# Overlapping the expert-mixing matmuls of one batch group with the FFN tail of the previous group

A Trainium2 kernel in raw Bass, reviewed for correctness before it was run.

## The reference

~~~python
import numpy as np
import jax
import jax.numpy as jnp
def _softmax(x, axis=-1):
    return jax.nn.softmax(x, axis=axis)
def _gelu(x):
    return jax.nn.gelu(x, approximate=True)
def _silu(x):
    return jax.nn.silu(x)
def _sigmoid(x):
    return jax.nn.sigmoid(x)
def _layernorm(x, axis=-1, eps=1e-05):
    m = jnp.mean(x, axis=axis, keepdims=True)
    v = jnp.var(x, axis=axis, keepdims=True)
    return (x - m) / jnp.sqrt(v + eps)
def _scatter_add(tgt, idx, src, axis=0):
    return tgt.at[idx].add(src)
def _segment_sum(src, seg, n):
    return jax.ops.segment_sum(src, seg, n)
kernel_name = 'mk_adaln_d1_jaxref_r8_09df8c'
def setup_inputs(seed: int=0):
    np.random.seed(seed)
    _w = jnp.asarray
    def _L0_attn_setup():
        import jax, jax.numpy as jnp
        import numpy as np
        D_MODEL = 128
        N_HEADS = 16
        LATENT_HEADS = 8
        LATENT_DIM = 64
        N_LATENTS = 64
        WINDOW = 32
        HEAD_DIM = D_MODEL // N_HEADS
        LAT_HD = LATENT_DIM // LATENT_HEADS
        B, S = (2, 512)
        def _pool_to_latents(x):
            Bx, Sx, C = x.shape
            chunk = max(1, Sx // N_LATENTS)
            return x.reshape(Bx, N_LATENTS, chunk, C).mean(axis=2)
        def _local_window_attn(Q, K, V):
            Bx, H, Sx, D = Q.shape
            W = WINDOW
            nb = Sx // W
            Qb = Q.reshape(Bx, H, nb, W, D)
            Kp = jnp.pad(K, ((0, 0), (0, 0), (W, 0), (0, 0))).reshape(Bx, H, nb + 1, W, D)
            Vp = jnp.pad(V, ((0, 0), (0, 0), (W, 0), (0, 0))).reshape(Bx, H, nb + 1, W, D)
            Kw = jnp.concatenate([Kp[:, :, :-1], Kp[:, :, 1:]], axis=3)
            Vw = jnp.concatenate([Vp[:, :, :-1], Vp[:, :, 1:]], axis=3)
            i = jnp.arange(W)[:, None]
            j = jnp.arange(2 * W)[None, :]
            base = (j > i) & (j <= i + W)
            blk0 = (jnp.arange(nb) > 0)[:, None, None] | (j >= W)[None, :, :]
            mask = base[None, :, :] & blk0
            sc = jnp.einsum('bhnid,bhnjd->bhnij', Qb, Kw) / np.sqrt(D).astype(np.float32)
            sc = jnp.where(mask[None, None], sc, -jnp.inf)
            p = jax.nn.softmax(sc, axis=-1)
            out = jnp.einsum('bhnij,bhnjd->bhnid', p, Vw)
            return out.reshape(Bx, H, Sx, D)
        key = jax.random.key(seed)
        ks = jax.random.split(key, 11)
        std = 0.02
        w = lambda k, shp: jax.random.normal(k, shp, jnp.float32) * std
        return {'x': jax.random.normal(ks[0], (B, S, D_MODEL), jnp.float32), 'wq': w(ks[1], (D_MODEL, D_MODEL)), 'wk': w(ks[2], (D_MODEL, D_MODEL)), 'wv': w(ks[3], (D_MODEL, D_MODEL)), 'wgq': w(ks[4], (D_MODEL, LATENT_DIM)), 'wgk': w(ks[5], (D_MODEL, LATENT_DIM)), 'wgv': w(ks[6], (D_MODEL, LATENT_DIM)), 'r_out_w': w(ks[7], (LATENT_DIM, D_MODEL)), 'gate_local_w': w(ks[8], (N_HEADS, HEAD_DIM)), 'gate_remote_w': w(ks[9], (N_HEADS, HEAD_DIM)), 'w_out': w(ks[10], (D_MODEL, D_MODEL))}
    _L0_attn_in = _L0_attn_setup()
    def _L0_ffn_setup():
        import jax, jax.numpy as jnp
        import numpy as np
        B, S, H, F, E = (8, 256, 128, 512, 8)
        INIT_LAMBDA = 0.2
        key = jax.random.key(seed)
        ks = jax.random.split(key, 12)
        std = 0.02
        return {'hidden_states': jax.random.normal(ks[0], (B, S, H), jnp.float32), 'gate_w1': jax.random.normal(ks[1], (H, H), jnp.float32) * 0.01, 'gate_b1': jnp.zeros((H,), jnp.float32), 'gate_w2': jax.random.normal(ks[2], (E, H), jnp.float32) * 0.01, 'gate_b2': jnp.full((E,), INIT_LAMBDA, jnp.float32), 'W1': jax.random.normal(ks[3], (F, H), jnp.float32) * std, 'b1': jax.random.normal(ks[4], (F,), jnp.float32) * std, 'W2': jax.random.normal(ks[5], (H, F), jnp.float32) * std, 'b2': jax.random.normal(ks[6], (H,), jnp.float32) * std, 'TW1': jax.random.normal(ks[7], (E, F, H), jnp.float32) * std, 'Tb1': jax.random.normal(ks[8], (E, F), jnp.float32) * std, 'TW2': jax.random.normal(ks[9], (E, H, F), jnp.float32) * std, 'Tb2': jax.random.normal(ks[10], (E, H), jnp.float32) * std}
    _L0_ffn_in = _L0_ffn_setup()
    _L0_c = _w((lambda *s: np.random.randn(*s).astype(np.float32) * 0.05)(32, 128))
    _L0_wmod = _w((lambda *s: np.random.randn(*s).astype(np.float32) * 0.05)(128, 6 * 128) * 128 ** (-0.5))
    _d = {'L0_attn_x': _L0_attn_in['x'], 'L0_attn_wq': _L0_attn_in['wq'], 'L0_attn_wk': _L0_attn_in['wk'], 'L0_attn_wv': _L0_attn_in['wv'], 'L0_attn_wgq': _L0_attn_in['wgq'], 'L0_attn_wgk': _L0_attn_in['wgk'], 'L0_attn_wgv': _L0_attn_in['wgv'], 'L0_attn_r_out_w': _L0_attn_in['r_out_w'], 'L0_attn_gate_local_w': _L0_attn_in['gate_local_w'], 'L0_attn_gate_remote_w': _L0_attn_in['gate_remote_w'], 'L0_attn_w_out': _L0_attn_in['w_out'], 'L0_ffn_gate_w1': _L0_ffn_in['gate_w1'], 'L0_ffn_gate_b1': _L0_ffn_in['gate_b1'], 'L0_ffn_gate_w2': _L0_ffn_in['gate_w2'], 'L0_ffn_gate_b2': _L0_ffn_in['gate_b2'], 'L0_ffn_W1': _L0_ffn_in['W1'], 'L0_ffn_b1': _L0_ffn_in['b1'], 'L0_ffn_W2': _L0_ffn_in['W2'], 'L0_ffn_b2': _L0_ffn_in['b2'], 'L0_ffn_TW1': _L0_ffn_in['TW1'], 'L0_ffn_Tb1': _L0_ffn_in['Tb1'], 'L0_ffn_TW2': _L0_ffn_in['TW2'], 'L0_ffn_Tb2': _L0_ffn_in['Tb2'], 'L0_c': _L0_c, 'L0_wmod': _L0_wmod}
    _x0 = _d['L0_attn_x']
    _d['L0_attn_x'] = jax.random.normal(jax.random.fold_in(jax.random.key(seed), 1), (32, 256, 128), dtype=_x0.dtype)
    del _x0
    return _d
def reference(L0_attn_x, L0_attn_wq, L0_attn_wk, L0_attn_wv, L0_attn_wgq, L0_attn_wgk, L0_attn_wgv, L0_attn_r_out_w, L0_attn_gate_local_w, L0_attn_gate_remote_w, L0_attn_w_out, L0_ffn_gate_w1, L0_ffn_gate_b1, L0_ffn_gate_w2, L0_ffn_gate_b2, L0_ffn_W1, L0_ffn_b1, L0_ffn_W2, L0_ffn_b2, L0_ffn_TW1, L0_ffn_Tb1, L0_ffn_TW2, L0_ffn_Tb2, L0_c, L0_wmod):
    def _L0_attn_ref(x, wq, wk, wv, wgq, wgk, wgv, r_out_w, gate_local_w, gate_remote_w, w_out):
        import jax, jax.numpy as jnp
        import numpy as np
        D_MODEL = 128
        N_HEADS = 16
        LATENT_HEADS = 8
        LATENT_DIM = 64
        N_LATENTS = 64
        WINDOW = 32
        HEAD_DIM = D_MODEL // N_HEADS
        LAT_HD = LATENT_DIM // LATENT_HEADS
        B, S = (2, 512)
        def _pool_to_latents(x):
            Bx, Sx, C = x.shape
            chunk = max(1, Sx // N_LATENTS)
            return x.reshape(Bx, N_LATENTS, chunk, C).mean(axis=2)
        def _local_window_attn(Q, K, V):
            Bx, H, Sx, D = Q.shape
            W = WINDOW
            nb = Sx // W
            Qb = Q.reshape(Bx, H, nb, W, D)
            Kp = jnp.pad(K, ((0, 0), (0, 0), (W, 0), (0, 0))).reshape(Bx, H, nb + 1, W, D)
            Vp = jnp.pad(V, ((0, 0), (0, 0), (W, 0), (0, 0))).reshape(Bx, H, nb + 1, W, D)
            Kw = jnp.concatenate([Kp[:, :, :-1], Kp[:, :, 1:]], axis=3)
            Vw = jnp.concatenate([Vp[:, :, :-1], Vp[:, :, 1:]], axis=3)
            i = jnp.arange(W)[:, None]
            j = jnp.arange(2 * W)[None, :]
            base = (j > i) & (j <= i + W)
            blk0 = (jnp.arange(nb) > 0)[:, None, None] | (j >= W)[None, :, :]
            mask = base[None, :, :] & blk0
            sc = jnp.einsum('bhnid,bhnjd->bhnij', Qb, Kw) / np.sqrt(D).astype(np.float32)
            sc = jnp.where(mask[None, None], sc, -jnp.inf)
            p = jax.nn.softmax(sc, axis=-1)
            out = jnp.einsum('bhnij,bhnjd->bhnid', p, Vw)
            return out.reshape(Bx, H, Sx, D)
        Bx, Sx, _ = x.shape
        chunk = max(1, Sx // N_LATENTS)
        Q = (x @ wq).reshape(Bx, Sx, N_HEADS, HEAD_DIM).transpose(0, 2, 1, 3)
        K = (x @ wk).reshape(Bx, Sx, N_HEADS, HEAD_DIM).transpose(0, 2, 1, 3)
        V = (x @ wv).reshape(Bx, Sx, N_HEADS, HEAD_DIM).transpose(0, 2, 1, 3)
        local = _local_window_attn(Q, K, V)
        GQ = (x @ wgq).reshape(Bx, Sx, LATENT_HEADS, LAT_HD).transpose(0, 2, 1, 3)
        GK = _pool_to_latents(x @ wgk).reshape(Bx, N_LATENTS, LATENT_HEADS, LAT_HD).transpose(0, 2, 1, 3)
        GV = _pool_to_latents(x @ wgv).reshape(Bx, N_LATENTS, LATENT_HEADS, LAT_HD).transpose(0, 2, 1, 3)
        lsc = jnp.einsum('bhsd,bhnd->bhsn', GQ, GK) / np.sqrt(LAT_HD).astype(np.float32)
        lmask = jnp.arange(N_LATENTS)[None, :] <= (jnp.arange(Sx) // chunk)[:, None]
        lsc = jnp.where(lmask[None, None], lsc, -jnp.inf)
        lp = jax.nn.softmax(lsc, axis=-1)
        rem = jnp.einsum('bhsn,bhnd->bhsd', lp, GV)
        rem = rem.transpose(0, 2, 1, 3).reshape(Bx, Sx, LATENT_DIM) @ r_out_w
        rem = rem.reshape(Bx, Sx, N_HEADS, HEAD_DIM).transpose(0, 2, 1, 3)
        gl = jax.nn.sigmoid(jnp.einsum('bhsd,hd->bhs', Q, gate_local_w))[..., None]
        gr = jax.nn.sigmoid(jnp.einsum('bhsd,hd->bhs', Q, gate_remote_w))[..., None]
        out = gl * local + gr * rem
        out = out.transpose(0, 2, 1, 3).reshape(Bx, Sx, D_MODEL)
        return out @ w_out
    def _L0_ffn_ref(hidden_states, gate_w1, gate_b1, gate_w2, gate_b2, W1, b1, W2, b2, TW1, Tb1, TW2, Tb2):
        import jax, jax.numpy as jnp
        import numpy as np
        B, S, H, F, E = (8, 256, 128, 512, 8)
        INIT_LAMBDA = 0.2
        x = hidden_states
        h = jax.nn.relu(jnp.einsum('bsh,oh->bso', x, gate_w1) + gate_b1)
        g = jnp.einsum('bso,eo->bse', h, gate_w2) + gate_b2
        g = g.mean(axis=1)
        mW1 = W1 + jnp.einsum('be,efh->bfh', g, TW1)
        mb1 = b1 + g @ Tb1
        mW2 = W2 + jnp.einsum('be,ehf->bhf', g, TW2)
        mb2 = b2 + g @ Tb2
        u = jax.nn.gelu(jnp.einsum('bsh,bfh->bsf', x, mW1) + mb1[:, None, :])
        out = jnp.einsum('bsf,bhf->bsh', u, mW2) + mb2[:, None, :]
        return out
    x = L0_attn_x
    mod = (_silu(L0_c) @ L0_wmod).reshape(L0_c.shape[0], 6, 1, -1)
    sa, ca, ga, sb, cb, gb = (mod[:, 0], mod[:, 1], mod[:, 2], mod[:, 3], mod[:, 4], mod[:, 5])
    ga = (2 * (ga >= 0) - 1) * jnp.maximum(jnp.abs(ga), 0.25)
    gb = (2 * (gb >= 0) - 1) * jnp.maximum(jnp.abs(gb), 0.25)
    h = _layernorm(x, axis=-1) * (1 + ca) + sa
    x = x + ga * _L0_attn_ref(h, L0_attn_wq, L0_attn_wk, L0_attn_wv, L0_attn_wgq, L0_attn_wgk, L0_attn_wgv, L0_attn_r_out_w, L0_attn_gate_local_w, L0_attn_gate_remote_w, L0_attn_w_out)
    h = _layernorm(x, axis=-1) * (1 + cb) + sb
    x = x + gb * _L0_ffn_ref(h, L0_ffn_gate_w1, L0_ffn_gate_b1, L0_ffn_gate_w2, L0_ffn_gate_b2, L0_ffn_W1, L0_ffn_b1, L0_ffn_W2, L0_ffn_b2, L0_ffn_TW1, L0_ffn_Tb1, L0_ffn_TW2, L0_ffn_Tb2)
    return x
_drawn_inputs = setup_inputs
def setup_inputs(seed=0):
    import zlib
    import numpy as np
    out = dict(_drawn_inputs(seed))
    spreads = {'L0_ffn_gate_b1': (0.0, 0.8), 'L0_ffn_gate_b2': (0.20000000298023224, 0.6)}
    factors = {'L0_attn_wq': 8.0,
     'L0_attn_wk': 8.0,
     'L0_attn_wv': 8.0,
     'L0_attn_wgq': 8.0,
     'L0_attn_wgk': 8.0,
     'L0_attn_wgv': 8.0,
     'L0_attn_r_out_w': 8.0,
     'L0_attn_gate_local_w': 8.0,
     'L0_attn_gate_remote_w': 8.0,
     'L0_attn_w_out': 8.0,
     'L0_ffn_gate_w1': 8.0,
     'L0_ffn_gate_w2': 8.0,
     'L0_ffn_W1': 3.666,
     'L0_ffn_b1': 8.0,
     'L0_ffn_W2': 3.603,
     'L0_ffn_b2': 28.388,
     'L0_ffn_TW1': 6.364,
     'L0_ffn_Tb1': 8.0,
     'L0_ffn_TW2': 6.353,
     'L0_ffn_Tb2': 8.0,
     'L0_c': 2.987,
     'L0_wmod': 2.968}
    for name, (base, spread) in spreads.items():
        noise = np.random.default_rng([zlib.crc32(name.encode()), seed]).standard_normal(out[name].shape)
        drawn = base * np.exp(spread * noise) if base else spread * noise
        out[name] = jnp.asarray(drawn.astype(out[name].dtype))
    for name, factor in factors.items():
        out[name] = (out[name] * factor).astype(out[name].dtype)
    return out
~~~

## The kernel before

This version passed the check below.

Parts that the change does not touch are left out, as marked.

~~~python
from contextlib import ExitStack
import numpy as np
import concourse.bass as bass
from concourse import mybir
F32 = mybir.dt.float32
ALU = mybir.AluOpType
ACT = mybir.ActivationFunctionType
AX = mybir.AxisListType
P = 128
D = 128
H, HD = 16, 8
LH = 8
W = 32
NL = 64
E = 8
HALF = 2 * W
BIG = 1e30
def adaln_block(nc, ins, out):
    x_d = ins["L0_attn_x"]
    B, S, _ = x_d.shape
    F = ins["L0_ffn_W1"].shape[0]
    T = S // P
    NB = S // W
    BT = P // W
    POOL = S // NL
    G = H // 4
    LG = LH // 4
    J = P // E
    GB = 8
    NG = B // GB
    FC = F // P
    KW = S + W
    SCALE = float(HD) ** -0.5
    N_KBD = 16 * G
    N_VBD = 16 * 4
    with ExitStack() as ctx:
        def sb(name, shape, dt=F32):
            return ctx.enter_context(nc.sbuf_tensor(name, shape, dt))
        def sem(name):
            return ctx.enter_context(nc.semaphore(name))
        SB = [ctx.enter_context(nc.psum_tensor(f"SB{k}", [P, 512], F32)) for k in range(4)]
        WB = [ctx.enter_context(nc.psum_tensor(f"WB{k}", [P, 512], F32)) for k in range(4)]
# ... lines 43 to 53 left out
        PT = sb("PT", [P, G * 2 * S + 2 * P])
# ... lines 55 to 80 left out
        GA = sb("GA", [P, B * D])
# ... lines 82 to 90 left out
        QT = [sb(f"QT{k}", [P, S]) for k in range(2)]
        K_ch = sb("K_ch", [P, S])
        KM = sb("KM", [P, 4, S])
        bd_scale = sb("bd_scale", [P, 4])
        KBD = sb("KBD", [P, H, KW])
        mask_rows = sb("mask_rows", [P, KW])
        GQT, GKT = sb("GQT", [P, S]), sb("GKT", [NL, NL])
        GKBD = sb("GKBD", [P, LH, NL])
        V_rows = sb("V_rows", [P, T, D])
        VBD = sb("VBD", [P, NB, 4, HD * G])
        GVBD = sb("GVBD", [P, 2, LG, W])
        mx, lmx = sb("mx", [P, 4, 8]), sb("lmx", [P, T, LH])
        PlA, PlB = sb("PlA", [P, 1, LH * W]), sb("PlB", [P, 2, LH * W])
        PL = sb("PL", [P, LG, S + P])
# ... lines 105 to 147 left out
        stored = [sem(f"stored{k}") for k in range(2)]
        def bc(ap, shape, *axes):
            for a in axes:
                ap = ap.unsqueeze(a)
# ... lines 152 to 173 left out
        PT_BANKS = SB
        ga_dram = nc.dram_tensor("ga_rows", (B, D), F32, kind="Internal").ap()
        v_dram = nc.dram_tensor("v_rows", (S, 4, HD * G), F32, kind="Internal").ap()
# ... lines 177 to 194 left out
        N_MOD, N_ATTN, N_W, N_TW = 16 * len(mod_w), 16 * len(attn_w), 16 * len(rest_w), 16 * 2 * E
        @block.sync
        def _(sp):
            def load_x(b):
                sp.dma_start(x_all[:, bass.ds(b * S, S)].rearrange("p (t d) -> p t d", t=T),
                             x_d[bass.ds(b, 1)].rearrange("b (t p) d -> p (b t) d", p=P)).then_inc(x_loaded, 16)
            def load(weights, loaded):
                for dst, src in weights:
                    sp.dma_start(dst[:] if not isinstance(dst, bass.AP) else dst, src).then_inc(loaded, 16)
            load_x(0)
            load(mod_w, mod_loaded)
# ... lines 206 to 238 left out
            with sp.Fori(0, NG) as g:
                for j in range(GB):
                    sp.wait_ge(o_ready, g * GB + (j + 1))
                    sp.dma_start(out[bass.ds(g * GB + j, 1)].rearrange("b (t p) d -> p (b t) d", p=P),
                                 o_sb[j % 2][:].rearrange("p (t d) -> p t d", t=T)).then_inc(stored[j % 2], 16)
            for k in range(2):
                sp.wait_ge(stored[k], 16 * B // 2)
        @block.gpsimd
        def _(pool):
            nc.gpsimd.memset(ident[:], 0.0).then_inc(mask_ready, 1)
            pool.wait_ge(mask_ready, 1)
            nc.gpsimd.affine_select(out=ident[:], in_=ident[:], compare_op=ALU.not_equal, fill=1.0, base=0,
# ... lines 251 to 255 left out
            def inv_std(b, aggr, mv, ve, eps, rstd, rstd_s):
                pool.wait_ge(aggr, T * (b + 1))
                nc.gpsimd.tensor_tensor(ve[:], mv[:, :, 1], eps_row[:], ALU.add).then_inc(eps, 1)
                pool.wait_ge(eps, b + 1)
                nc.gpsimd.tensor_tensor(rstd[:], ve[:], minus_half[:], ALU.pow).then_inc(rstd_s, 1)
            def step(it):
# ... lines 262 to 270 left out
                if has(it, 1):
                    b = it - 1
                    pool.wait_ge(gq_ready, 2 * (b + 1))
                    nc.gpsimd.tensor_tensor(GKBD[0:NL], bc(GKT[:], [NL, LH, NL], 1),
                                            bc(head[0:NL, 0:LH], [NL, LH, NL], 2), ALU.mult).then_inc(gkbd_ready, 1)
                if has(it, 3):
                    b = it - 3
                    pool.wait_ge(yga_ready, b + 1)
                    xb = x_all[:, bass.ds(b * S, S)]
                    nc.gpsimd.tensor_tensor(xb, xb, y_ga[:], ALU.add).then_inc(x1_ready, 1)
                if has(it, 2):
                    b = it - 2
                    pool.wait_ge(ag_ready, b + 1)
                    pool.wait_ge(remg_ready, b + 1)
                    at_least(pool, y_done, b)
                    nc.gpsimd.tensor_tensor(attT[:], a_gated[:], rem_g[:], ALU.add).then_inc(att_ready, 1)
            def after(it):
                if it == 0:
# ... lines 289 to 295 left out
                if it == 1:
                    pool.wait_ge(ga_ready, 1)
                    pool.dma_start(ga_dram, ga_row).then_inc(ga_stored, 16)
                    pool.wait_ge(ga_stored, 16)
                    pool.dma_start(GA[:], bc(ga_dram.rearrange("b d -> (b d)"), [P, B * D], 0)).then_inc(ga_loaded, 16)
                for e in (2 * it, 2 * it + 1):
                    pool.dma_start(TW1[J * e:J * e + J], ins["L0_ffn_TW1"][e].rearrange("(i j) h -> j i h", j=J)
# ... lines 303 to 307 left out
        def _(act):
# ... lines 309 to 315 left out
            def step(it):
# ... lines 317 to 338 left out
                if has(it, 2):
# ... lines 340 to 348 left out
                    for q in range(4):
                        act.wait_ge(pt_done, 4 * b + (q + 1))
                        t, gp = divmod(q, 2)
                        dst = PT[:, gp * 4 * S:(gp + 1) * 4 * S].rearrange("p (k s) -> p k s", s=S)[:, :, t * P:(t + 1) * P]
                        nc.scalar.copy(dst, SB[q][:].rearrange("p (k s) -> p k s", s=P)).then_inc(pt_copied, 1)
                if has(it, 4):
                    b = it - 4
                    act.wait_ge(x2T_done, b + 1)
                    nc.scalar.activation(h2T[:, bass.ds(b * S, S)], SB[0][:, 0:S], ACT.Identity,
                                         scale=cb1T[:, bass.ds(b, 1)], bias=sbT[:, bass.ds(b, 1)]).then_inc(h2T_ready, 1)
                    act.wait_ge(hid_done, b + 1)
                    nc.scalar.activation(SB[1][:, 0:S], SB[1][:, 0:S], ACT.Relu, bias=gate_b1[:],
                                         accum_out=hsum[:, bass.ds(b, 1)]).then_inc(hid_summed, 1)
                if has(it, 0):
                    act.wait_ge(xT_done, it + 1)
# ... lines 364 to 366 left out
                    nc.scalar.activation(hT[:], SB[0][:, 0:S], ACT.Identity, scale=ca1T[:, bass.ds(it, 1)],
                                         bias=saT[:, bass.ds(it, 1)]).then_inc(hT_ready, 1)
                if has(it, 1):
                    b = it - 1
# ... lines 371 to 379 left out
            def after(it):
                if it == 0:
# ... lines 382 to 384 left out
                    for k in range(2):
                        nc.scalar.copy(gate_w[:, k, :].rearrange("p (h d) -> p h d", d=HD),
                                       bc(SB[2][:, k * H:(k + 1) * H], [P, H, HD], 2)).then_inc(gate_w_ready, 1)
                if it == 1:
                    act.wait_ge(wT_done, 1)
                    nc.scalar.copy(W1T[:], WB[3][:]).then_inc(wT_ready, 1)
                    act.wait_ge(wT_done, 2)
                    nc.scalar.copy(W2T[:].rearrange("p c h -> p (c h)"), WB[3][:]).then_inc(wT_ready, 1)
                    act.wait_ge(wT_done, 3)
                    nc.scalar.copy(gate_w1T[:], WB[3][:, 0:P]).then_inc(wT_ready, 1)
                    nc.scalar.copy(gate_w2T[:], WB[3][:, P:P + E]).then_inc(wT_ready, 1)
            pipeline(act, step, after)
            with act.Fori(0, NG) as g:
                for j in range(GB):
                    act.wait_ge(ffn1_done, g * GB + (j + 1))
                    if j >= 2:
                        act.wait_ge(ffn2_done, g * GB + (j - 1))
                    for c in range(FC):
                        nc.scalar.activation(u[j % 2][:, c, :], WB[2 * (j % 2) + c // 2][:, (c % 2) * S:(c % 2 + 1) * S],
                                             ACT.Gelu_apprx_tanh, bias=mb1T[:, c, bass.ds(g * GB + j, 1)]
                                             ).then_inc(gelu_done, 1)
        @block.vector
        def _(dve):
# ... lines 408 to 442 left out
            def lowered(b, k):
                dve.wait_ge(mx_ready, 4 * b + (k + 1))
                at_least(dve, pt_done, 4 * b + (k - 3))
                nc.vector.tensor_tensor(Pr[:, k, :].rearrange("p (w h c) -> p h w c", w=2, h=8),
                                        SB[k][:].rearrange("p (h w c) -> p h w c", w=2, h=8),
                                        bc(mx[:, k, :], [P, 8, 2, W], 2, 2), ALU.subtract).then_inc(s_sub, 1)
            latent_tiles = ((0, PlA, W), (1, PlB, NL))
            def latent_maximum(b, t, m):
# ... lines 451 to 453 left out
            def latent_lowered(b, t, pl, m):
                dve.wait_ge(lmx_ready, 2 * b + (t + 1))
                at_least(dve, lpt_done, 2 * b)
                nc.vector.tensor_tensor(pl[:].rearrange("p k (h n) -> p h k n", n=W),
                                        WB[1 - t][:, 0:LH * m].rearrange("p (h k n) -> p h k n", h=LH, n=W),
                                        bc(lmx[:, t, :], [P, LH, m // W, W], 2, 2), ALU.subtract).then_inc(ls_sub, 1)
            def step(it):
                if has(it, 0):
# ... lines 462 to 482 left out
                if has(it, 1):
# ... lines 484 to 486 left out
                    nc.vector.tensor_tensor(GVBD[:].rearrange("p k g (h d) -> p (k g) h d", h=4),
                                            bc(WB[1][:, 0:2 * LG * HD].rearrange("p (n d) -> p n d", d=HD), [P, 2 * LG, 4, HD], 2),
                                            bc(pool_bd[:].rearrange("p (h d) -> p h d", h=4), [P, 2 * LG, 4, HD], 1),
                                            ALU.mult).then_inc(gvbd_ready, 1)
                if has(it, 3):
                    b = it - 3
                    dve.wait_ge(y_done, b + 1)
                    if isinstance(it, int) and it == 3:
                        dve.wait_ge(ga_loaded, 16)
                    at_least(dve, x1_ready, b)
                    nc.vector.tensor_tensor(y_ga[:].rearrange("p (t d) -> p t d", t=T),
                                            WB[3][:, 0:S].rearrange("p (t d) -> p t d", t=T),
                                            bc(GA[:, bass.ds(b * D, D)], [P, T, D], 1), ALU.mult).then_inc(yga_ready, 1)
                if has(it, 2):
                    b = it - 2
# ... lines 502 to 505 left out
                if has(it, 0):
                    dve.wait_ge(hT_ready, it + 1)
                    nc.vector.tensor_reduce(hpT[:], hT[:].rearrange("p (n k) -> p n k", k=POOL), AX.X, ALU.add
                                            ).then_inc(hp_ready, 1)
                if has(it, 2):
# ... lines 511 to 513 left out
                    at_least(dve, att_ready, b)
                    nc.vector.scalar_tensor_tensor(a_gated[:], tg[:, 0, :], 1.0, a_loc[:], ALU.add, ALU.mult).then_inc(ag_ready, 1)
                    dve.wait_ge(rem_done, b + 1)
                    nc.vector.scalar_tensor_tensor(rem_g[:], tg[:, 1, :], 1.0, WB[3][:, 0:S], ALU.add, ALU.mult
                                                   ).then_inc(remg_ready, 1)
                if has(it, 1):
# ... lines 520 to 529 left out
            def after(it):
                if it == 0:
                    dve.wait_ge(attn_loaded, N_ATTN)
                    then(nc.vector.tensor_copy(wv[:].rearrange("p (h d g) -> p g h d", h=4, d=HD),
                                               wv_in[:].rearrange("p (g h d) -> p g h d", g=G, h=4)))
                    then(nc.vector.tensor_tensor(gate_cols[:, 0:2 * H].rearrange("p (k h) -> p k h", k=2), bc(head[:], [P, 2, H], 1),
                                                 bc(gate_col[:], [P, 2, H], 2), ALU.mult))
                    nc.vector.tensor_scalar(w_out_half[:], w_out[:], 0.5, None, ALU.mult).then_inc(attn_w_ready, 1)
                    for g, sign, size, dst in ((WB[2][0:B, 0:D], ga_sign, ga_abs, ga_row), (WB[2][:, P:P + B], gb_sign, gb_abs, gbT)):
                        then(nc.vector.tensor_scalar(sign[:], g, 0.0, 2.0, ALU.is_ge, ALU.mult))
                        then(nc.vector.scalar_tensor_tensor(size[:], sign[:], -1.0, g, ALU.add, ALU.mult))
                        then(nc.vector.tensor_scalar(size[:], size[:], 0.25, None, ALU.max))
                        then(nc.vector.scalar_tensor_tensor(dst[:], sign[:], -1.0, size[:], ALU.add, ALU.mult))
                    nc.vector.memset(wait_carrier[:], 0.0).then_inc(ga_ready, 1)
                    dve.wait_ge(mask_ready, 6)
                    then(nc.vector.tensor_copy(ones_bd[:].rearrange("p (h d) -> p h d", h=4), bc(quad[:], [P, 4, HD], 2)))
                    then(nc.vector.tensor_scalar(pool_bd[:], ones_bd[:], 1.0 / POOL, None, ALU.mult))
                    then(nc.vector.tensor_tensor(tri4[:].rearrange("p (k c) -> p k c", k=4), tri[:].rearrange("p (k c) -> p k c", k=4),
                                                 bc(quad[:], [P, 4, W], 2), ALU.mult))
                    then(nc.vector.tensor_reduce(cur[:], tri4[:].rearrange("p (k c) -> p c k", k=4), AX.X, ALU.add))
                    then(nc.vector.tensor_scalar(win[:, 0:W], cur[:], -BIG, None, ALU.mult))
                    then(nc.vector.tensor_scalar(win[:, W:HALF], cur[:], 1.0, BIG, ALU.subtract, ALU.mult))
                    for q in range(4):
                        rows = slice(W * q, W * q + W)
                        first = 0 if q % 2 == 0 else W
                        then(nc.vector.tensor_copy(mask_rows[rows, first:first + S].rearrange("p (k j) -> p k j", j=HALF),
                                                   bc(win[rows, :], [W, S // HALF, HALF], 1)))
                        if q % 2 == 0:
                            then(nc.vector.tensor_copy(mask_rows[rows, S:KW], win[rows, 0:W]))
                            then(nc.vector.memset(mask_rows[rows, 0:W], -BIG))
                        else:
                            then(nc.vector.tensor_copy(mask_rows[rows, 0:W], win[rows, W:HALF]))
                    for k, half in ((0, slice(64, P)), (1, slice(0, 64))):
                        then(nc.vector.tensor_copy(QT[k][half, :].rearrange("p (n j) -> p n j", j=64), bc(ident[half, half], [64, S // 64, 64], 1)))
                    then(nc.vector.tensor_copy(GQT[NL:P, :].rearrange("p (n k) -> p n k", k=POOL), bc(ident[NL:P, NL:P], [NL, NL, POOL], 2)))
                    then(nc.vector.tensor_scalar(GKBD[NL:P], bc(tri[NL:P, NL:P], [NL, LH, NL], 1), 1.0, BIG, ALU.subtract, ALU.mult))
                    then(nc.vector.tensor_copy(e_rows[:], bc(ident[0:E, 0:E], [E, E, J], 2)))
                    then(nc.vector.tensor_reduce(jmask[:], ident[:].rearrange("p (e j) -> p j e", j=J), AX.X, ALU.add))
                    nc.vector.memset(wait_carrier[:], 0.0).then_inc(masks_ready, 1)
            pipeline(dve, step, after)
            dve.wait_ge(g_done, 1)
            nc.vector.tensor_scalar(gT[:], SB[0][0:E, 0:B], 1.0 / S, gate_b2[:], ALU.mult, ALU.add).then_inc(g_ready, 1)
            dve.wait_ge(g_done, 2)
            for g in range(NG):
                nc.vector.tensor_tensor(Gd[:, g * J * GB:(g + 1) * J * GB].rearrange("p (j b) -> p j b", j=J),
                                        bc(SB[1][:, g * GB:(g + 1) * GB], [P, J, GB], 1), bc(jmask[:], [P, J, GB], 2),
                                        ALU.mult).then_inc(g_ready, 1)
            dve.wait_ge(g_done, 3)
            for c in range(FC):
                nc.vector.tensor_scalar(mb1T[:, c, :], SB[2][:, c * B:(c + 1) * B], b1_col[:, c:c + 1], None, ALU.add
                                        ).then_inc(g_ready, 1)
            then(nc.vector.tensor_scalar(mb2T[:], SB[2][:, FC * B:(FC + 1) * B], b2_col[:], None, ALU.add))
            nc.vector.tensor_tensor(gmb2T[:], mb2T[:], gbT[:], ALU.mult).then_inc(g_ready, 1)
            banks = SB + WB
            dve.wait_ge(g_ready, 1 + NG + FC + 1)
            with dve.Fori(0, NG) as g:
                for m in range(16):
                    dve.wait_ge(mix_done, g * 16 + (m + 1))
                    psum = banks[m % 8][:].rearrange("p (r b) -> p r b", b=GB)
                    if m < 8:
                        dst = mW1[:, :, m * 64:(m + 1) * 64].rearrange("p b r -> p r b")
                        base = W1T[:, m * 64:(m + 1) * 64]
                    else:
                        c, half = divmod(m - 8, 2)
                        dst = mW2[:, c, :, half * 64:half * 64 + 64].rearrange("p b r -> p r b")
                        base = W2T[:, c, half * 64:half * 64 + 64]
                    nc.vector.tensor_tensor(dst, psum, bc(base, [P, 64, GB], 2), ALU.add).then_inc(mixed, 1)
                def out_row(j):
                    dve.wait_ge(fin_done, g * GB + (j + 1))
                    if j >= 2:
                        dve.wait_ge(stored[j % 2], g * (16 * GB // 2) + 16 * (j // 2))
                    nc.vector.tensor_tensor(o_sb[j % 2][:], SB[2 + j % 2][:, 0:S], x_all[:, bass.ds((g * GB + j) * S, S)],
                                            ALU.add).then_inc(o_ready, 1)
                for j in range(GB):
                    dve.wait_ge(ffn2_done, g * GB + (j + 1))
                    if j >= 2:
                        dve.wait_ge(fin_done, g * GB + (j - 1))
                    nc.vector.tensor_scalar(fT[j % 2][:], SB[j % 2][:, 0:S], gbT[:, bass.ds(g * GB + j, 1)],
                                            gmb2T[:, bass.ds(g * GB + j, 1)], ALU.mult, ALU.add).then_inc(fT_ready, 1)
                    if j >= 1:
                        out_row(j - 1)
                out_row(GB - 1)
                for k in range(2):
                    dve.wait_ge(stored[k], (g + 1) * (16 * GB // 2))
        @block.tensor
        def _(pe):
            mm = nc.tensor.matmul
            pe.wait_ge(mask_ready, 2)
            pe.wait_ge(silu_ready, 1)
            nc.tensor.transpose(WB[1][:, 0:B], silu_b[:], ident[0:B, 0:B]).then_inc(siluT_done, 1)
            pe.wait_ge(siluT_ready, 1)
            for n, k in enumerate((0, 1, 3, 4)):
                mm(WB[0][:, n * B:(n + 1) * B], wmod[:, k * D:(k + 1) * D], siluT[:], start=True, stop=True)
            mm(WB[2][:, P:P + B], wmod[:, 5 * D:6 * D], siluT[:], start=True, stop=True)
            mm(WB[2][0:B, 0:D], siluT[:], wmod[:, 2 * D:3 * D], start=True, stop=True).then_inc(mod_done, 1)
            def projections(it):
                b = it - 1
                pe.wait_ge(hT_ready, b + 1)
                bank_free(pe, it, (2, ls_sub, 2, 2))
                mm(WB[0][:, S:2 * S], wk[:], hT[:], start=True, stop=True)
                mm(WB[0][:, 0:S], wq[:], hT[:], start=True, stop=True).then_inc(qk_done, 1)
                pe.wait_ge(hp_ready, b + 1)
                bank_free(pe, it, (2, ls_sub, 2, 1))
                mm(WB[1][0:NL, 0:S], wgq[:], hT[:], start=True, stop=True)
                mm(WB[1][0:NL, S:S + NL], wgk[:], hpT[:], start=True, stop=True).then_inc(gqk_done, 1)
                bank_free(pe, it, (3, remg_ready, 1, 1), (2, vrows_ready, 1, 1))
                if isinstance(it, int) and it == 1:
                    pe.wait_ge(attn_w_ready, 1)
                if isinstance(it, int) and it == 2:
                    pe.wait_ge(wT_ready, 4)
                for t in range(T):
                    last = mm(WB[3][:, t * D:(t + 1) * D], hT[:, t * P:(t + 1) * P], wv[:], start=True, stop=True)
                last.then_inc(v_done, 1)
                bank_free(pe, it, (2, tg_ready, 1, 1))
                if isinstance(it, int) and it == 1:
                    pe.wait_ge(ga_ready, 1)
                    pe.wait_ge(gate_w_ready, 2)
                for k in range(2):
                    last = mm(WB[2][:, k * S:(k + 1) * S], gate_w[:, k, :], hT[:], start=True, stop=True)
                last.then_inc(gates_done, 1)
            def scores(it):
                b = it - 1
                pe.wait_ge(qt_ready, 2 * (b + 1))
                pe.wait_ge(kbd_loaded, N_KBD * (b + 1))
                if isinstance(it, int) and it == 1:
                    pe.wait_ge(masks_loaded, 16 * 4)
                users = [((0, hT_ready, 1, 1), (4, h2T_ready, 1, 1)), ((4, hid_summed, 1, 1), (2, pt_copied, 4, 2)),
                         ((2, a_ready, 1, 1),), ((2, pt_copied, 4, 4),)]
                for k in range(4):
                    t, hh = divmod(k, 2)
                    bank_free(pe, it, *users[k])
                    for q in range(BT):
                        blk = BT * t + q
                        last = mm(SB[k][W * q:W * q + W, :].rearrange("p (h j) -> p h j", h=8),
                                  QT[hh][:, W * blk:W * blk + W],
                                  KBD[:, 8 * hh:8 * hh + 8, W * blk:W * blk + HALF], start=True, stop=True)
                    last.then_inc(s_ready, 1)
            def probs_T(it):
                b = it - 2
                for q in range(4):
                    pe.wait_ge(p_ready, 4 * b + (q + 1))
                    for k in range(4):
                        g2, before = divmod(k, 2)
                        o = ((1 - before) * 8 + 4 * g2) * W
                        last = nc.tensor.transpose(SB[q][:, k * P:(k + 1) * P], Pr[:, q, o:o + P], ident[:])
                    last.then_inc(pt_done, 1)
            def latent_T(it):
# ... lines 677 to 679 left out
                for g in range(LG):
                    nc.tensor.transpose(WB[0][:, g * P:(g + 1) * P], PlA[:, 0, g * P:(g + 1) * P], ident[:])
                for g in range(LG):
                    last = nc.tensor.transpose(WB[0][:, (2 + g) * P:(3 + g) * P], PlB[:, 0, g * P:(g + 1) * P], ident[:])
                last.then_inc(lpt_done, 1)
                bank_free(pe, it, (1, gq_ready, 2, 2))
                for g in range(LG):
                    last = nc.tensor.transpose(WB[1][:, g * P:(g + 1) * P], PlB[:, 1, g * P:(g + 1) * P], ident[:])
                last.then_inc(lpt_done, 1)
            def values(it):
# ... lines 690 to 692 left out
                for kb in range(NB):
                    for g in range(G):
                        o = g * 2 * S + kb * W
                        if kb < NB - 1:
                            pt = PT[:, o:o + 2 * (S + W)].rearrange("p (k s) -> p k s", k=2)[:, :, 0:W]
                            dst = SB[2][W * g:W * g + W, kb * W:kb * W + HALF].rearrange("p (k s) -> p k s", k=2)
                        else:
                            pt, dst = PT[:, o:o + W], SB[2][W * g:W * g + W, kb * W:kb * W + W]
                        mm(dst, VBD[:, kb].rearrange("p h (d g) -> p g (h d)", g=G)[:, g, :], pt, start=(kb == 0),
                           stop=(kb == NB - 1), skip_group_check=True)
                for before in range(2):
                    for g in range(G):
                        o = (2 * g + before) * S
                        last = mm(SB[2][W * g:W * g + W, S:2 * S], ones_bd[:], PT[:, o:o + S], start=False,
                                  stop=(before == 1), skip_group_check=True)
                last.then_inc(pv_done, 1)
            def latent_values(it):
# ... lines 710 to 721 left out
            def latent_value_rows(it):
                bank_free(pe, it, (2, lpt_copied, 2, 2), (1, gq_ready, 2, 2))
                wgv_h = wgv[:].rearrange("p (g h d) -> p g h d", g=LG, h=4)
                for k in range(2):
                    for h in range(4):
                        last = mm(WB[1][W * h:W * h + W, k * 16:(k + 1) * 16].rearrange("p (g d) -> p g d", g=LG),
                                  hpT[:, k * W:(k + 1) * W], wgv_h[:, :, h, :], start=True, stop=True)
                last.then_inc(gv_done, 1)
            def latent_scores(it):
# ... lines 731 to 733 left out
                for t, m in ((0, W), (1, NL)):
                    if t == 0:
                        pe.wait_ge(gvbd_ready, b + 1)
                    else:
                        bank_free(pe, it, (2, remn_ready, 1, 1), (1, qt_ready, 2, 2))
                    mm(WB[1 - t][:, 0:8 * m].rearrange("p (h j) -> p h j", h=8), GQT[:, t * P:(t + 1) * P],
                       GKBD[:, :, 0:m], start=True, stop=True).then_inc(ls_ready, 1)
            def step(it):
                if has(it, 1):
# ... lines 743 to 749 left out
                if has(it, 3):
# ... lines 751 to 753 left out
                    for t in range(T):
                        last = mm(WB[3][:, t * P:(t + 1) * P], attT[:, t * P:(t + 1) * P], w_out_half[:], start=True,
                                  stop=True)
                    last.then_inc(y_done, 1)
                if has(it, 4):
                    pe.wait_ge(xn_d_s, T * (it - 4 + 1))
                    bank_free(pe, it, (2, pt_copied, 4, 1), (5, h2T_ready, 1, 1))
                    for t in range(T):
                        last = nc.tensor.transpose(SB[0][:, t * P:(t + 1) * P], xn_d[:, t, :], ident[:])
                    last.then_inc(x2T_done, 1)
                if has(it, 2):
# ... lines 765 to 767 left out
                    for t in range(T):
                        last = mm(WB[3][:, t * P:(t + 1) * P], r_out[:, t, :], rem_n[:], start=True, stop=True)
                    last.then_inc(rem_done, 1)
                if has(it, 4):
                    b = it - 4
                    pe.wait_ge(h2T_ready, b + 1)
                    bank_free(pe, it, (2, pt_copied, 4, 2), (5, hid_summed, 1, 1))
                    mm(SB[1][:, 0:S], gate_w1T[:], h2T[:, bass.ds(b * S, S)], start=True, stop=True
                       ).then_inc(hid_done, 1)
                if has(it, 0):
                    pe.wait_ge(xn_a_s, T * (it + 1))
                    bank_free(pe, it, (4, h2T_ready, 1, 1), (2, pt_copied, 4, 1), (1, hT_ready, 1, 1))
                    for t in range(T):
                        last = nc.tensor.transpose(SB[0][:, t * P:(t + 1) * P], xn_a[:, t, :], ident[:])
                    last.then_inc(xT_done, 1)
                if has(it, 1):
                    latent_scores(it)
                    scores(it)
            def after(it):
                if it == 0:
                    pe.wait_ge(attn_loaded, N_ATTN)
                    nc.tensor.transpose(SB[1][:, 0:D], wq[:], ident[:]).then_inc(wqT_done, 1)
                    pe.wait_ge(wqT_ready, 1)
                    pe.wait_ge(attn_w_ready, 1)
                    mm(SB[2][:, 0:2 * H], wqT, gate_cols[:, 0:2 * H], start=True, stop=True).then_inc(gate_w_done, 1)
                if it == 1:
                    pe.wait_ge(w_loaded, N_W)
                    pe.wait_ge(vrows_ready, 1)
                    for c in range(FC):
                        last = nc.tensor.transpose(WB[3][:, c * P:(c + 1) * P], W1[:, c, :], ident[:])
                    last.then_inc(wT_done, 1)
                    pe.wait_ge(wT_ready, 1)
                    for c in range(FC):
                        last = nc.tensor.transpose(WB[3][:, c * P:(c + 1) * P], W2[:, c * P:(c + 1) * P], ident[:])
                    last.then_inc(wT_done, 1)
                    pe.wait_ge(wT_ready, 2)
                    nc.tensor.transpose(WB[3][:, 0:P], gate_w1, ident[:])
                    nc.tensor.transpose(WB[3][:, P:P + E], gate_w2, ident[0:E, 0:E]).then_inc(wT_done, 1)
            pipeline(pe, step, after)
            pe.wait_ge(hid_summed, B)
            pe.wait_ge(yga_ready, B)
            mm(SB[0][0:E, 0:B], gate_w2T[:], hsum[:], start=True, stop=True).then_inc(g_done, 1)
            pe.wait_ge(g_ready, 1)
            mm(SB[1][:, 0:B], e_rows[:].rearrange("e k j -> e (k j)"), gT[:], start=True, stop=True).then_inc(g_done, 1)
            for c in range(FC):
                mm(SB[2][:, c * B:(c + 1) * B], tb1[:, c * P:(c + 1) * P], gT[:], start=True, stop=True)
            mm(SB[2][:, FC * B:(FC + 1) * B], tb2[:], gT[:], start=True, stop=True).then_inc(g_done, 1)
            banks = SB + WB
            pe.wait_ge(tw_loaded, N_TW)
            pe.wait_ge(g_ready, 1 + NG + FC + 1)
            with pe.Fori(0, NG) as g:
                for m in range(16):
                    if m >= 8:
                        pe.wait_ge(mixed, g * 16 + (m - 7))
                    for k in range(4):
                        if m < 8:
                            lhsT = TW1[:, 4 * m + k, :]
                        else:
                            c, half = divmod(m - 8, 2)
                            lhsT = TW2[:, 4 * half + k, c * P:(c + 1) * P]
                        last = mm(banks[m % 8][:, k * P:(k + 1) * P], lhsT, Gd[:, bass.ds(g * (J * GB), J * GB)],
                                  start=True, stop=True)
                    last.then_inc(mix_done, 1)
                def ffn1(j):
                    if j < 2:
                        pe.wait_ge(mixed, g * 16 + 16)
                    else:
                        pe.wait_ge(gelu_done, g * (FC * GB) + FC * (j - 1))
                    for c in range(FC):
                        last = mm(WB[2 * (j % 2) + c // 2][:, (c % 2) * S:(c % 2 + 1) * S], mW1[:, j, c * P:(c + 1) * P],
                                  h2T[:, bass.ds((g * GB + j) * S, S)], start=True, stop=True)
                    last.then_inc(ffn1_done, 1)
                def final_T(j):
                    pe.wait_ge(fT_ready, g * GB + (j + 1))
                    if j >= 2:
                        pe.wait_ge(o_ready, g * GB + (j - 1))
                    for t in range(T):
                        last = nc.tensor.transpose(SB[2 + j % 2][:, t * P:(t + 1) * P], fT[j % 2][:, t * P:(t + 1) * P], ident[:])
                    last.then_inc(fin_done, 1)
                ffn1(0)
                ffn1(1)
                for j in range(GB):
                    pe.wait_ge(gelu_done, g * (FC * GB) + FC * (j + 1))
                    if j >= 2:
                        pe.wait_ge(fT_ready, g * GB + (j - 1))
                    for c in range(FC):
                        last = mm(SB[j % 2][:, 0:S], mW2[:, c, j, :], u[j % 2][:, c, :], start=(c == 0), stop=(c == FC - 1))
                    last.then_inc(ffn2_done, 1)
                    if j + 2 < GB:
                        ffn1(j + 2)
                    if j >= 1:
                        final_T(j - 1)
                final_T(GB - 1)
                pe.wait_ge(o_ready, (g + 1) * GB)
_NAMES = ["L0_attn_x", "L0_attn_wq", "L0_attn_wk", "L0_attn_wv", "L0_attn_wgq", "L0_attn_wgk", "L0_attn_wgv",
          "L0_attn_r_out_w", "L0_attn_gate_local_w", "L0_attn_gate_remote_w", "L0_attn_w_out", "L0_ffn_gate_w1",
          "L0_ffn_gate_b1", "L0_ffn_gate_w2", "L0_ffn_gate_b2", "L0_ffn_W1", "L0_ffn_b1", "L0_ffn_W2", "L0_ffn_b2",
          "L0_ffn_TW1", "L0_ffn_Tb1", "L0_ffn_TW2", "L0_ffn_Tb2", "L0_c", "L0_wmod"]
def kernel(**inputs):
    import concourse.bacc as bacc
    from concourse.bass_utils import run_bass_kernel_spmd
    nc = bacc.Bacc("TRN2", target_bir_lowering=False, num_devices=1)
    arrays, ins = {}, {}
    for name in _NAMES:
        a = np.ascontiguousarray(inputs[name])
        arrays[f"in_{name}"] = a
        ins[name] = nc.dram_tensor(f"in_{name}", a.shape, mybir.dt.from_np(a.dtype), kind="ExternalInput").ap()
    x = arrays["in_L0_attn_x"]
    out = nc.dram_tensor("out_x", x.shape, mybir.dt.from_np(x.dtype), kind="ExternalOutput").ap()
    adaln_block(nc, ins, out)
    r = run_bass_kernel_spmd(nc, [arrays], core_ids=[0])
    return r.results[0]["out_x"]
~~~

## The change

The final phase forms mixed FFN weights for eight batches at a time and then runs the FFN on them. The change splits the sixteen mixing steps between two PSUM halves: steps 0 to 7 (mW1) use WB and steps 8 to 15 (mW2) use SB. The mW1 mixing of group g+1 and its first two FFN-in matmuls can then run inside the tail of group g. A prologue handles the first group's mW1, the loop makes NG - 1 trips, and the last group is peeled off without the look-ahead.

~~~diff
--- before.py
+++ after.py
@@ -579,39 +579,48 @@
                 nc.vector.tensor_scalar(mb1T[:, c, :], SB[2][:, c * B:(c + 1) * B], b1_col[:, c:c + 1], None, ALU.add
                                         ).then_inc(g_ready, 1)
             then(nc.vector.tensor_scalar(mb2T[:], SB[2][:, FC * B:(FC + 1) * B], b2_col[:], None, ALU.add))
             nc.vector.tensor_tensor(gmb2T[:], mb2T[:], gbT[:], ALU.mult).then_inc(g_ready, 1)
-            banks = SB + WB
-            dve.wait_ge(g_ready, 1 + NG + FC + 1)
-            with dve.Fori(0, NG) as g:
-                for m in range(16):
-                    dve.wait_ge(mix_done, g * 16 + (m + 1))
-                    psum = banks[m % 8][:].rearrange("p (r b) -> p r b", b=GB)
-                    if m < 8:
-                        dst = mW1[:, :, m * 64:(m + 1) * 64].rearrange("p b r -> p r b")
-                        base = W1T[:, m * 64:(m + 1) * 64]
-                    else:
-                        c, half = divmod(m - 8, 2)
-                        dst = mW2[:, c, :, half * 64:half * 64 + 64].rearrange("p b r -> p r b")
-                        base = W2T[:, c, half * 64:half * 64 + 64]
-                    nc.vector.tensor_tensor(dst, psum, bc(base, [P, 64, GB], 2), ALU.add).then_inc(mixed, 1)
-                def out_row(j):
-                    dve.wait_ge(fin_done, g * GB + (j + 1))
-                    if j >= 2:
-                        dve.wait_ge(stored[j % 2], g * (16 * GB // 2) + 16 * (j // 2))
-                    nc.vector.tensor_tensor(o_sb[j % 2][:], SB[2 + j % 2][:, 0:S], x_all[:, bass.ds((g * GB + j) * S, S)],
-                                            ALU.add).then_inc(o_ready, 1)
+            def mixed_rows(g, m):
+                dve.wait_ge(mix_done, g * 16 + (m + 1))
+                psum = (WB if m < 8 else SB)[m % 4][:].rearrange("p (r b) -> p r b", b=GB)
+                if m < 8:
+                    dst = mW1[:, :, m * 64:(m + 1) * 64].rearrange("p b r -> p r b")
+                    base = W1T[:, m * 64:(m + 1) * 64]
+                else:
+                    c, half = divmod(m - 8, 2)
+                    dst = mW2[:, c, :, half * 64:half * 64 + 64].rearrange("p b r -> p r b")
+                    base = W2T[:, c, half * 64:half * 64 + 64]
+                nc.vector.tensor_tensor(dst, psum, bc(base, [P, 64, GB], 2), ALU.add).then_inc(mixed, 1)
+            def out_row(g, j):
+                dve.wait_ge(fin_done, g * GB + (j + 1))
+                if j >= 2:
+                    dve.wait_ge(stored[j % 2], g * (16 * GB // 2) + 16 * (j // 2))
+                nc.vector.tensor_tensor(o_sb[j % 2][:], SB[2 + j % 2][:, 0:S], x_all[:, bass.ds((g * GB + j) * S, S)],
+                                        ALU.add).then_inc(o_ready, 1)
+            def group(g, last):
+                for m in range(8, 16):
+                    mixed_rows(g, m)
                 for j in range(GB):
                     dve.wait_ge(ffn2_done, g * GB + (j + 1))
                     if j >= 2:
                         dve.wait_ge(fin_done, g * GB + (j - 1))
                     nc.vector.tensor_scalar(fT[j % 2][:], SB[j % 2][:, 0:S], gbT[:, bass.ds(g * GB + j, 1)],
                                             gmb2T[:, bass.ds(g * GB + j, 1)], ALU.mult, ALU.add).then_inc(fT_ready, 1)
+                    if not last and j >= GB - 2:
+                        for m in range(4 * (j - GB + 2), 4 * (j - GB + 3)):
+                            mixed_rows(g + 1, m)
                     if j >= 1:
-                        out_row(j - 1)
-                out_row(GB - 1)
+                        out_row(g, j - 1)
+                out_row(g, GB - 1)
                 for k in range(2):
                     dve.wait_ge(stored[k], (g + 1) * (16 * GB // 2))
+            dve.wait_ge(g_ready, 1 + NG + FC + 1)
+            for m in range(8):
+                mixed_rows(0, m)
+            with dve.Fori(0, NG - 1) as g:
+                group(g, False)
+            group(NG - 1, True)
         @block.tensor
         def _(pe):
             mm = nc.tensor.matmul
             pe.wait_ge(mask_ready, 2)
@@ -811,55 +820,79 @@
             mm(SB[1][:, 0:B], e_rows[:].rearrange("e k j -> e (k j)"), gT[:], start=True, stop=True).then_inc(g_done, 1)
             for c in range(FC):
                 mm(SB[2][:, c * B:(c + 1) * B], tb1[:, c * P:(c + 1) * P], gT[:], start=True, stop=True)
             mm(SB[2][:, FC * B:(FC + 1) * B], tb2[:], gT[:], start=True, stop=True).then_inc(g_done, 1)
-            banks = SB + WB
+            def mix(g, m):
+                for k in range(4):
+                    if m < 8:
+                        lhsT = TW1[:, 4 * m + k, :]
+                    else:
+                        c, half = divmod(m - 8, 2)
+                        lhsT = TW2[:, 4 * half + k, c * P:(c + 1) * P]
+                    last = mm((WB if m < 8 else SB)[m % 4][:, k * P:(k + 1) * P], lhsT,
+                              Gd[:, bass.ds(g * (J * GB), J * GB)], start=True, stop=True)
+                last.then_inc(mix_done, 1)
+            def ffn1(g, j):
+                if j < 2:
+                    pe.wait_ge(mixed, g * 16 + 8)
+                else:
+                    pe.wait_ge(gelu_done, g * (FC * GB) + FC * (j - 1))
+                for c in range(FC):
+                    last = mm(WB[2 * (j % 2) + c // 2][:, (c % 2) * S:(c % 2 + 1) * S], mW1[:, j, c * P:(c + 1) * P],
+                              h2T[:, bass.ds((g * GB + j) * S, S)], start=True, stop=True)
+                last.then_inc(ffn1_done, 1)
+            def ffn2(g, j):
+                pe.wait_ge(gelu_done, g * (FC * GB) + FC * (j + 1))
+                if j == 0:
+                    pe.wait_ge(mixed, g * 16 + 16)
+                if j >= 2:
+                    pe.wait_ge(fT_ready, g * GB + (j - 1))
+                for c in range(FC):
+                    last = mm(SB[j % 2][:, 0:S], mW2[:, c, j, :], u[j % 2][:, c, :], start=(c == 0), stop=(c == FC - 1))
+                last.then_inc(ffn2_done, 1)
+            def final_T(g, j):
+                pe.wait_ge(fT_ready, g * GB + (j + 1))
+                if j >= 2:
+                    pe.wait_ge(o_ready, g * GB + (j - 1))
+                for t in range(T):
+                    last = nc.tensor.transpose(SB[2 + j % 2][:, t * P:(t + 1) * P], fT[j % 2][:, t * P:(t + 1) * P], ident[:])
+                last.then_inc(fin_done, 1)
+            def group(g, last):
+                for m in range(8, 16):
+                    if m >= 12:
+                        pe.wait_ge(mixed, g * 16 + (m - 3))
+                    mix(g, m)
+                for j in range(GB):
+                    ffn2(g, j)
+                    if j + 2 < GB:
+                        ffn1(g, j + 2)
+                    if not last and j == GB - 2:
+                        for m in range(4):
+                            if m % 2 == 0:
+                                pe.wait_ge(gelu_done, g * (FC * GB) + FC * (GB - 1 + m // 2))
+                            mix(g + 1, m)
+                    if not last and j == GB - 1:
+                        for m in range(4, 8):
+                            pe.wait_ge(mixed, g * 16 + (16 + m - 3))
+                            mix(g + 1, m)
+                    if j >= 1:
+                        final_T(g, j - 1)
+                final_T(g, GB - 1)
+                if not last:
+                    ffn1(g + 1, 0)
+                    ffn1(g + 1, 1)
+                    pe.wait_ge(o_ready, (g + 1) * GB)
             pe.wait_ge(tw_loaded, N_TW)
             pe.wait_ge(g_ready, 1 + NG + FC + 1)
-            with pe.Fori(0, NG) as g:
-                for m in range(16):
-                    if m >= 8:
-                        pe.wait_ge(mixed, g * 16 + (m - 7))
-                    for k in range(4):
-                        if m < 8:
-                            lhsT = TW1[:, 4 * m + k, :]
-                        else:
-                            c, half = divmod(m - 8, 2)
-                            lhsT = TW2[:, 4 * half + k, c * P:(c + 1) * P]
-                        last = mm(banks[m % 8][:, k * P:(k + 1) * P], lhsT, Gd[:, bass.ds(g * (J * GB), J * GB)],
-                                  start=True, stop=True)
-                    last.then_inc(mix_done, 1)
-                def ffn1(j):
-                    if j < 2:
-                        pe.wait_ge(mixed, g * 16 + 16)
-                    else:
-                        pe.wait_ge(gelu_done, g * (FC * GB) + FC * (j - 1))
-                    for c in range(FC):
-                        last = mm(WB[2 * (j % 2) + c // 2][:, (c % 2) * S:(c % 2 + 1) * S], mW1[:, j, c * P:(c + 1) * P],
-                                  h2T[:, bass.ds((g * GB + j) * S, S)], start=True, stop=True)
-                    last.then_inc(ffn1_done, 1)
-                def final_T(j):
-                    pe.wait_ge(fT_ready, g * GB + (j + 1))
-                    if j >= 2:
-                        pe.wait_ge(o_ready, g * GB + (j - 1))
-                    for t in range(T):
-                        last = nc.tensor.transpose(SB[2 + j % 2][:, t * P:(t + 1) * P], fT[j % 2][:, t * P:(t + 1) * P], ident[:])
-                    last.then_inc(fin_done, 1)
-                ffn1(0)
-                ffn1(1)
-                for j in range(GB):
-                    pe.wait_ge(gelu_done, g * (FC * GB) + FC * (j + 1))
-                    if j >= 2:
-                        pe.wait_ge(fT_ready, g * GB + (j - 1))
-                    for c in range(FC):
-                        last = mm(SB[j % 2][:, 0:S], mW2[:, c, j, :], u[j % 2][:, c, :], start=(c == 0), stop=(c == FC - 1))
-                    last.then_inc(ffn2_done, 1)
-                    if j + 2 < GB:
-                        ffn1(j + 2)
-                    if j >= 1:
-                        final_T(j - 1)
-                final_T(GB - 1)
-                pe.wait_ge(o_ready, (g + 1) * GB)
+            for m in range(8):
+                if m >= 4:
+                    pe.wait_ge(mixed, m - 3)
+                mix(0, m)
+            ffn1(0, 0)
+            ffn1(0, 1)
+            with pe.Fori(0, NG - 1) as g:
+                group(g, False)
+            group(NG - 1, True)
 _NAMES = ["L0_attn_x", "L0_attn_wq", "L0_attn_wk", "L0_attn_wv", "L0_attn_wgq", "L0_attn_wgk", "L0_attn_wgv",
           "L0_attn_r_out_w", "L0_attn_gate_local_w", "L0_attn_gate_remote_w", "L0_attn_w_out", "L0_ffn_gate_w1",
           "L0_ffn_gate_b1", "L0_ffn_gate_w2", "L0_ffn_gate_b2", "L0_ffn_W1", "L0_ffn_b1", "L0_ffn_W2", "L0_ffn_b2",
           "L0_ffn_TW1", "L0_ffn_Tb1", "L0_ffn_TW2", "L0_ffn_Tb2", "L0_c", "L0_wmod"]
~~~

## The check

The check is the build for the chip, then a run in the instruction-level simulator with its race detector on. The run must end, and the outputs must be finite and agree with the reference within bounds. The ways it can end:

A. it passes
B. a data race: two accesses to the same memory (SBUF, PSUM or DRAM) that nothing orders, a PSUM bank conflict among them
C. a semaphore race: a wait that different increments can meet, or an increment or clear that is not ordered with a wait and can change what the wait sees
D. deadlock or hang: instructions wait on each other for ever, whether the build finds the cycle, the simulator stops, or the run times out
E. NaN or inf turns up in an output or on the way
F. wrong values: finite, but they differ from the reference by more than the check allows
G. a read of memory that was never written or still holds another tile's data, or an access out of bounds
H. the build refuses the kernel: no space, an operand or instruction that the hardware rules do not allow, or a check of the builder such as low-precision accumulation
I. the chip stops the program with an error

## The review, before the run

Sizes: B=32, S=256, GB=8, NG=4, FC=4.

**Counts and order.** PE issues mix as (0,0..7), then (g,8..15) and (g+1,0..7) per trip, then (3,8..15). DVE consumes in the same order, because `range(4 * (j - GB + 2), 4 * (j - GB + 3))` gives 0..3 at j=6 and 4..7 at j=7. The targets `g * 16 + (m + 1)` therefore match. `ffn1_done` is still raised in batch order, so the unchanged ACT loop over NG stays aligned. Each of these semaphores is raised by one engine, in order. `stored[k]` has one store in flight at a time.

**WB reuse at the group seam (least trusted).**
- mix(g+1,0) and mix(g+1,1) write WB[0] and WB[1], last read by gelu j=6. PE waits for `gelu_done` at g*32+28, which is exactly j=6.
- m=2 and m=3 write WB[2] and WB[3], last read by gelu j=7. The wait is for g*32+32.
- m=4..7 wait for `mixed` at g*16+17..20, which is the reader of the same bank four steps earlier.
- ffn1(g+1,0) and ffn1(g+1,1) wait for (g+1)*16+8, so every mW1 step has been read out of WB and written to mW1.

**mW1 overwritten while still read.** ffn1(g,7) is issued at j=5, before mix(g+1,0) at j=6. DVE writes mW1 only after `mix_done` for that step. For m=0 and m=1 this rests on PE completing in order. The Trainium skill's TensorE page states that matmuls start and end in program order, and the passing kernel already relies on it by incrementing only on `last`. From m=2 on, the gelu wait also proves it.

**mW2.** mix(g,8) follows ffn2(g-1,7) on PE, and DVE waits for its increment before writing. ffn2(g,0) waits for `mixed` at g*16+16.

**SB reuse.** Steps 8..11 of the next group carry no wait of their own.
- SB[0] and SB[1] are free because final_T(g,7) waited for `fT_ready` at g*8+8.
- SB[2] and SB[3] are free through `pe.wait_ge(o_ready, (g + 1) * GB)`.
- Steps 12..15 wait for `mixed` at g*16+9..12.
- For g=0, the `g_ready` wait of 10 covers SB[0..2]. SB[3] and all of WB were already written in the old code under the same waits.

**u across the seam.** ACT has no `ffn2_done` wait for j<2. ffn1(g+1,0) comes after final_T(g,7), which waited for fT of j=7, so ffn2(g,6) and ffn2(g,7) are complete before ACT may write u[0] or u[1].

**fT and o_sb.** out_row(7) waits for `fin_done` at g*8+8 before the next group writes fT. The closing `stored` waits are retained, so o_sb is free.

**Deadlock, j=6 and j=7.**
- PE's wait for gelu j=7 needs ffn1(7) and ffn2(5), both issued by then.
- mix(g+1,4) needs DVE's mixed_rows(g+1,0), which follows fT(6) and needs ffn2(6) and mix(g+1,0), both issued by then.
- DVE's out_row(5) needs final_T(5), which PE issues before ffn2(7).
- final_T(7) needs out_row(5), which precedes fT(7) on DVE.
- mixed_rows(g+1,4..7) precede out_row(6), and PE's ffn1(g+1,·) comes after final_T(7). No cycle remains.

**PSUM banks.** The Trainium skill's PSUM page warns of two engines in the same bank and quadrant. While ACT reads WB[2..3], PE writes WB[0..1]; every later same-bank access is behind one of the waits above. Each start/stop group is contiguous within its bank.

**Indices and Python.** `Gd[:, bass.ds(g * (J * GB), J * GB)]` with g+1 at most 3 ends at 512, the full width. The highest prefetched h2T slice ends at 6656 of 8192. Expressions such as `(g + 1) * GB` were used before, and integer arguments in the peeled group match those elsewhere. The `last` flag in `group` is a parameter, separate from the `last` inside `mix` and `ffn1`.

**Numerics.** Operands and accumulation order are unchanged, and no buffer is read before its first write.

Chances: A 91%, B 4%, C 1%, D 1%, E 0.5%, F 1%, G 0.5%, H 0.9%, I 0.1%.
Forecast: A.

## The result

The version passed the check.

## Which parts matter

Each of these was run through the same check:

- the change without its part at lines 609 to 614 (from `if j >= 1:`) of the kernel before: deadlocked ("DeadlockException: Deadlock detected! / simulate(): machine quiescent with 40 timeline(s) still parked — deadlock: /   core 0 I-2403: parked on DeviceAcquire { device: Engine { engine: PE, component: WAIT_STAGE }, role: OTHER, parts: DeviceParts { mask: 65535, mode: 0 } }")
- the change without its part at lines 815 to 861 (from `banks = SB + WB`) of the kernel before: read memory that it had not written, or went out of bounds ("RuntimeError: Attempt to read data for psum tensor WB1 (id: 6) accessed memory that's partially uninitialized")

## Why

The tail of one group now shares banks and weight buffers with the head of the next. Five places carry the risk.

**Both engines must agree on the bank of each step.** PE writes `(WB if m < 8 else SB)[m % 4]` in `mix`, and DVE reads the same expression in `mixed_rows`. The run that kept the old PE code shows what a mismatch costs. There the first four steps go to SB through `banks[m % 8]`, while DVE looks in WB. The run failed with `psum tensor WB1` partially uninitialized. WB[0] had been filled over all 512 columns by `projections`, so a read of the wrong bank there would meet written data. That fits the report naming WB1 first.

**DVE must drain what PE fills.** The run without the DVE part at lines 609 to 614 deadlocked. As that range reads, it holds the look-ahead, the prologue and every call of `group`. In code order, PE passes its `g_ready` wait for 10, issues steps 0 to 3, and at m = 4 reaches `pe.wait_ge(mixed, m - 3)`. The `mixed` increment it needs comes from `mixed_rows(0, 0)`, whose call is gone. The printed message agrees, with an instruction parked on PE's wait stage, but it does not name the wait.

**WB at the seam.** GELU of j = 6 reads WB[0] and WB[1], and j = 7 reads WB[2] and WB[3]. `FC * (GB - 1 + m // 2)` gives 28 at m = 0 and 32 at m = 2. `ffn2(g, 6)` has already waited for 28, so the second wait is the one that carries the load. Without it, step 2 could write WB[2] while ACT still reads it (not run). Steps 4 to 7 wait for `mixed` at g*16 + 17 to 20, which is the reader of the same bank four steps earlier.

**The split of the old wait for 16.** `ffn1` for j < 2 used to wait for all sixteen steps and now waits for `g * 16 + 8`. That suffices for mW1 and for WB. The other half reappears in `ffn2`: `if j == 0: pe.wait_ge(mixed, g * 16 + 16)`. Without it, `ffn2(g, 0)` could read mW2 too early and overwrite SB[0] before DVE drained step 12 (not run).

**SB and the weights across the seam.** Steps 8 to 11 of the next group have no wait of their own.
- SB[0] and SB[1] are freed by `final_T(g, 7)`, which waits for `fT_ready` at g*8 + 8.
- SB[2] and SB[3] are freed by the retained `pe.wait_ge(o_ready, (g + 1) * GB)`. Dropping that line would let step 10 or 11 land under `out_row` (not run).
- mW1 is last read by `ffn1(g, 7)`, issued at j = 5. DVE rewrites it only after the `mix_done` of a later PE matmul. A look-ahead step issued ahead of `ffn1(g, 7)` would lose that cover (not run).
- u is protected twice. `ffn1(g + 1, 0)` follows `final_T(g, 7)`. It also waits for steps 4 to 7 on DVE, which come after DVE's `ffn2_done` wait for j = 7.

No cycle forms. DVE places `mixed_rows(g + 1, 0..3)` after fT(6) and before `out_row(g, 5)`. PE places the matching steps after `ffn2(g, 6)` and before `final_T(g, 5)`. The two orders agree, and the same holds at j = 7.

Both runs remove large parts, so they show that the two engines must change together. They do not test any single wait; those rest on reading the code and on the full version passing.

## On a chip

For steps 0 and 1 of the look-ahead, the safety of mW1 rests on an earlier matmul finishing before a later one, which the Trainium skill's TensorE page states for the chip. Whether the overlap saves any time is open: nothing shown measures it.

## The review in hindsight

The forecast was right. What decided it was the seam check, which turned `gelu_done` into 28 and 32, matched them to the WB pairs of j = 6 and j = 7, and then followed SB, mW1, mW2 and u into the next group. The deadlock walk over j = 6 and j = 7 closed the other large risk.

There are small gaps. The review gave the reuse waits for steps 4 to 7 as "`mixed` at g*16+17..20", which covers only the look-ahead. The prologue's own `pe.wait_ge(mixed, m - 3)` was not worked out: it gives 1 to 4 and is correct. It also never set the two bank expressions of `mix` and `mixed_rows` side by side, although one of the runs failed on exactly such a mismatch. Its account of the wait for 28 was right; `ffn2(g, 6)` had already met that value, so this wait is a second cover.

## What to carry to other kernels

When work is pulled from one loop trip into the tail of the trip before, write down the bank of every step on the producer and on the consumer and compare them: the run with only one side changed read a bank the producer had not filled. Check too that every step the producer waits on is still called on the other engine, in the prologue, the loop and the peeled last trip, since the run without the DVE calls deadlocked. Two TensorE matmuls start and complete in program order, though a weight load may be pulled ahead of matmuls in flight; reuse of a PSUM bank read by another engine needs a wait.
